# A change to a kernel

A Trainium2 kernel in raw Bass. Each change is traced through the code before it is run; then its result is given, and at the end why.

## The inputs

The reference program's inputs, by name, type and shape:

~~~text
x: float32 [3125, 128]
src: int32 [103125]
dst: int32 [103125]
edge_attr_64: float32 [103125, 64]
L0_gnn_W1: float32 [128, 128]
L0_gnn_b1: float32 [128]
L0_gnn_W2: float32 [128, 128]
L0_gnn_b2: float32 [128]
L1_gnn_W_in: float32 [128, 128]
L1_gnn_b_in: float32 [128]
L1_gnn_W_out: float32 [128, 128]
L1_gnn_b_out: float32 [128]
L1_gnn_w_ih: float32 [384, 256]
L1_gnn_w_hh: float32 [384, 128]
L1_gnn_b_ih: float32 [384]
L1_gnn_b_hh: float32 [384]
L2_gnn_u: float32 [64, 64]
L2_gnn_w1: float32 [256, 256]
L2_gnn_b1: float32 [256]
L2_gnn_w2: float32 [256, 256]
L2_gnn_b2: float32 [256]
L2_gnn_w3: float32 [256, 128]
L2_gnn_b3: float32 [128]
L3_gnn_Ws0: float32 [128, 256]
L3_gnn_Wn0: float32 [128, 256]
L3_gnn_b0: float32 [256]
L3_gnn_Ws1: float32 [256, 128]
L3_gnn_Wn1: float32 [256, 128]
L3_gnn_b1: float32 [128]
~~~

## The kernel

This version passes the check below. Parts that the changes do not touch are left out, as marked.

~~~python
from contextlib import ExitStack
import concourse.bass as bass
from concourse import mybir
F32 = mybir.dt.float32
F32R = mybir.dt.float32r
BF16 = mybir.dt.bfloat16
FP16 = mybir.dt.float16
U8 = mybir.dt.uint8
I32 = mybir.dt.int32
ALU = mybir.AluOpType
ACT = mybir.ActivationFunctionType
AX = mybir.AxisListType
N = 3125
E = 103125
D = 128
DE = 64
LO, HI = 125, 25
# ... lines 18 to 43 left out
CH = 392
NC = 8
NP = CH * NC
# ... lines 47 to 53 stand in the diff
FOLD_AT = (10, 12, 14, 16, 18, 20)
DEG_AT = {52: (0, 20), 62: (20, 24)}
assert LO * HI == N and EPP * LO == E and GP * GE == EPP and NBK * BW == N and NQ * QL == NBK and NE * EW == N and NGP * 2 - 1 == NE
def gnn_program(nc, x, src, dst, edge_attr, p, out):
    with ExitStack() as ctx:
        def sb(name, shape, dt):
            return ctx.enter_context(nc.sbuf_tensor(name, shape, dt))
        def sem(name):
            return ctx.enter_context(nc.semaphore(name))
        counts = sb("counts", [LO, HI, NP], U8)
        xT = sb("xT", [D, NP], F32)
        eaT = sb("eaT", [D, NP], F32)
# ... lines 66 to 89 stand in the diff
        deg_d = nc.dram_tensor("deg_d", [NP], F32).ap()
        row_d = nc.dram_tensor("row_d", [N], F32).ap()
# ... lines 92 to 94 left out
        before = free[:, 0:GP * NS * 2].bitcast(BF16).rearrange("p (g b) -> p g b", g=GP)
# ... lines 96 to 141 left out
        l2w2 = wl1[:, 3 * D:7 * D].rearrange("p (k n) -> p k n", k=2)
# ... lines 143 to 149 stand in the diff
        bias_f = eaT[bias_rows, 0:3 * D]
        bias_part = eaT[bias_rows, 3 * D:6 * D].bitcast(BF16)[:, 0:3 * D]
        bias_bf = wl1[bias_rows, 0:3 * D].bitcast(BF16)[:, 0:3 * D]
        has_edges = eaT[bias_rows, :].bitcast(BF16)[:, 0:NP]
        edge_rows = eaT[bias_rows, :].bitcast(BF16)[:, NP:2 * NP]
# ... lines 155 to 158 left out
        C_BIN, C_BOUT, C_MIN, C_MOUT, C_MID, C_LOW = 22, 23, 24, 25, 26, 27
# ... lines 160 to 166 stand in the diff
        g_bad = small[:, 6:7]
        g_most = small[:, 8:9]
        g_any = small[:, 9:10]
        g_flag = small[0:1, 15:16].bitcast(I32)
        s = {n: sem(n) for n in (
            "edges_in x_in w_in const_made far_made tail_out table_out last_made starts_made idx_made pool_w dve_w act_w "
            "slots_clean list_made list_t list_kept lo_hot key_hot dst_hot unit_made unit_kept ea_made ea_kept deg_t "
# ... lines 174 to 180 stand in the diff
            "next_in sqrt_made row_out g_rounded"
        ).split()}
        g_loaded = [sem(f"g_loaded{k}") for k in range(8)]
        g_rows_in = [sem(f"g_rows_in{k}") for k in range(8)]
# ... lines 185 to 205 left out
        def set_buffer(u, m):
            o, n = 2 * SET_D * CH if u % 2 else (m % 2) * SET_D * CH, SETS[u][1]
# ... lines 208 to 222 stand in the diff
        BACK_BANK = ((4, 5, 6, 7, 4, 5, 6), (7, 7, 7, 7, 7, 7, 7), (4, 5, 6, 7, 4, 5, 6))
        PARTS_OF = ((0, 3, 5, NGR), (0, 3, 5, NGR), (0, 3, 5, NGR), (0, 3, 5, NGR))
# ... lines 225 to 260 left out
        def wait_scaled(eng, i, k):
            eng.wait_ge(s["norm_za" if scaled_by_act(i, k) else "norm_zd"], scaled_count(i, k))
# ... lines 263 to 291 left out
        GENERAL = (("attr", dst), (src, dst), (src, dst), (src, dst), ("ones", src), (dst, src), (src, dst), (src, dst))
        def rounded_before(k):
            return sum(1 for source, target in GENERAL[:k] if not isinstance(source, str))
        def flag_of(eng):
            eng.wait_ge(s["flag_made"], 2)
            return eng.value_load(g_flag, min_val=0, max_val=1)
        def general_sources(pool, k, taken, after):
            source, target = GENERAL[k]
            with pool.If(taken):
                for name, value in after:
                    pool.wait_ge(s[name], value)
                nc.gpsimd.iota(node_no, pattern=[[1, NP]], base=0, channel_multiplier=0,
                               allow_small_or_imprecise_dtypes=True).then_inc(s["g_table_made"], 1)
# ... lines 305 to 314 stand in the diff
                    pool.wait_ge(s["g_used"], j + (EPP * k + 1))
                    pool.dma_start(g_key_i, target.rearrange("(p e) -> p e", p=LO)[:, bass.ds(j, 1)]).then_inc(g_loaded[k], 16)
                    if source == "attr":
                        pool.dma_start(g_rows[:, 0:DE],
                                       edge_attr.rearrange("(p e) f -> p (e f)", p=LO)[:, bass.ds(j * DE, DE)]).then_inc(g_rows_in[k], 16)
# ... lines 320 to 326 left out
        def general_one_hots(dve, k, taken, keep):
            step = 16 if isinstance(GENERAL[k][0], str) else 32
            with dve.If(taken):
                dve.wait_ge(s["g_table_made"], 2 * k + 2)
                with dve.Fori(0, EPP) as j:
                    dve.wait_ge(g_loaded[k], j * step + step)
                    dve.wait_ge(s["g_used"], j + (EPP * k + 1))
                    nc.vector.tensor_copy(g_key, g_key_i).then_inc(s["g_key_made"], 1)
# ... lines 335 to 341 stand in the diff
                    last = keep(c)
                last.then_inc(s["g_kept"], 1)
                dve.wait_ge(s["g_kept"], k + 1)
        def general_products(pe, k, taken, after):
            source = GENERAL[k][0]
            kind, rows = (F32, g_rows) if isinstance(source, str) else (F32R, g_rows_r)
# ... lines 348 to 372 left out
        def _(sp):
# ... lines 374 to 381 left out
            for e in range(NE):
                first = sp.value_load(starts_i[0:1, e:e + 1])
# ... lines 384 to 431 left out
            with sp.If(taken):
# ... lines 433 to 439 stand in the diff
            nc.gpsimd.iota(block_no, pattern=[[1, NS]], base=0, channel_multiplier=0,
# ... lines 441 to 448 stand in the diff
            nc.gpsimd.memset(cols[:, C_EPS:C_EPS + 1], EPS).then_inc(s["const_made"], 1)
            nc.gpsimd.memset(ones_bf, 1.0).then_inc(s["const_made"], 1)
            nc.gpsimd.memset(eaT[:, N:NP], 0.0).then_inc(s["pad_made"], 1)
# ... lines 452 to 463 left out
            for q in range(NQ):
                pool.wait_ge(s["idx_made"], q + 1)
                nc.gpsimd.indirect_dma_start(lists_i[:, q * 2 * SLOTS:(q + 1) * 2 * SLOTS], None, lists_d,
                                             bass.IndirectOffsetOnAxis(list_idx[:QL, q:q + 1], 0)).then_inc(list_in[q], 16)
            pool.wait_ge(s["flag_part"], 1)
# ... lines 469 to 475 stand in the diff
            last.then_inc(s["bias_w_made"], 1)
            taken = flag_of(pool)
            general_sources(pool, 0, taken, [("fold_kept", 2), ("unit_kept", NU), ("ea_kept", NGP)])
# ... lines 479 to 500 stand in the diff
        def _(act):
            def col_load(c, ap, n):
                act.dma_start(cols[0:ap.shape[0] // n, c:c + n], ap.rearrange("(k p) -> p k", k=n)).then_inc(s["w_in"], 16)
# ... lines 504 to 525 left out
            act.dma_start(cols[0:DE, C_U:C_U + 1], p["L2_gnn_u"][0:1, :].rearrange("a f -> f a")).then_inc(s["w_in"], 16)
            col_load(C_BIN, p["L1_gnn_b_in"], 1)
# ... lines 528 to 534 stand in the diff
                    act.wait_ge(s["list_t"], 2 * q + 2)
                    nc.scalar.activation(kept[:, q * QL:(q + 1) * QL, :],
                                         bank[7][:, :].bitcast(BF16)[:, k * 256:(k + 1) * 256].rearrange("p (j c) -> p c j", j=2)[:, 0:QL, :],
                                         ACT.Copy).then_inc(s["list_kept"], 1)
            def odd_list(e):
                first = act.value_load(starts_i[0:1, e:e + 1])
# ... lines 541 to 595 left out
            def widen_set(q, pair, h, u, counting=True):
                c = pair * 2 + h
                m = h * 2 + u // 2
                act.wait_ge(s["set_a_used"], pair * 4 + (16 * q + m + 1))
                nc.scalar.activation(set_buffer(u, m), counts[:, SETS[u][0]:sum(SETS[u]), chunk(c)], ACT.Copy).then_inc(s["set_a_ready"], 1)
                if q < 3 and u == 3 and counting:
                    count_leaving(c + NC * q)
            def rest_of_sum(q, done):
                for pair in range(NC // 2):
                    for h in range(2):
                        for u in (1, 3):
                            if (pair, h, u) not in done:
                                widen_set(q, pair, h, u)
# ... lines 609 to 628 left out
            def keep_back(i, k):
                g, n = GROUPS[k]
                act.wait_ge(s["norm_back"], NGR * i + k + 1)
                nc.scalar.activation(xT[:, g * LO:(g + n) * LO], bank[BACK_BANK[i][k]][:, 0:n * LO], ACT.Copy).then_inc(s["xt_a"], 1)
# ... lines 633 to 688 left out
            widen_set(2, 0, 0, 3, False)
            high_part(0, 6)
# ... lines 691 to 714 stand in the diff
                if c >= 1:
                    act.wait_ge(s["gate_y"], c)
                nc.scalar.activation(tmp[:, 0, :], bank[0][:, 0:CH], ACT.Sigmoid, bias=cols[:, C_BR:C_BR + 1]).then_inc(s["gate_r"], 1)
                act.wait_ge(s["gates_done"], 4 * c + 2)
                nc.scalar.activation(tmp[:, 1, :], bank[1][:, 0:CH], ACT.Sigmoid, bias=cols[:, C_BZ:C_BZ + 1]).then_inc(s["gate_z"], 1)
# ... lines 720 to 796 left out
        def _(dve):
# ... lines 798 to 861 left out
                    nc.vector.tensor_tensor(g_bad[:LO, :], g_bad[:LO, :], g_most[:LO, :], ALU.max).then_inc(s["flag_part"], 1)
# ... lines 863 to 877 left out
            def conv(q, pair, off, u):
                m = off * 3 + u // 2
                dve.wait_ge(s["set_d_used"], pair * 6 + (24 * q + m + 1))
                nc.vector.tensor_copy(set_buffer(u, m), counts[:, SETS[u][0]:sum(SETS[u]), chunk(pair * 2 + off)]).then_inc(s["set_d_ready"], 1)
# ... lines 882 to 885 left out
# ... lines 886 to 892 stand in the diff
            dve.wait_ge(s["flag_made"], 1)
            nc.vector.tensor_scalar(g_flag, bank[3][0:1, 0:1], 0.0, None, ALU.is_gt).then_inc(s["flag_made"], 1)
            taken = flag_of(dve)
            general_one_hots(dve, 0, taken, lambda c: nc.vector.tensor_copy(eaT[0:DE + 1, chunk(c)], bank[c][0:DE + 1, 0:CH]))
            with dve.If(taken):
                dve.wait_ge(s["deg_again"], 32)
                dve.wait_ge(s["sqrt_made"], 1)
                nc.vector.tensor_scalar(in_inv[:, :], dis_col[:, :], 1.0, None, ALU.max).then_inc(s["deg_again"], 1)
                dve.wait_ge(s["deg_again"], 33)
                nc.vector.reciprocal(in_inv[:, :], in_inv[:, :]).then_inc(s["in_ready"], 1)
                nc.vector.tensor_scalar(dis_col[:, :], dis_col[:, :], 1.0, None, ALU.min).then_inc(s["deg_again"], 1)
                nc.vector.tensor_copy(set_buffer(0, 0), counts[:, SETS[0][0]:sum(SETS[0]), chunk(0)]).then_inc(s["deg_again"], 1)
# ... lines 905 to 936 left out
            def neighbour_sum(q, dest, more=None, then=None, unrolled=False, first_last=True, squared=False, early=None):
# ... lines 938 to 944 left out
                    nc.vector.tensor_tensor(kept, bank[off][:, 0:CH], rowb[:, chunk(c)], ALU.mult).then_inc(s["sum_kept"], 1)
# ... lines 946 to 974 left out
            def statistics(i, k):
                g, n = GROUPS[k]
                part = part_of(i, k)
# ... lines 978 to 1011 left out
            def keep_back(i, k):
                g, n = GROUPS[k]
                dve.wait_ge(s["norm_back"], NGR * i + k + 1)
                nc.vector.tensor_copy(xT[:, g * LO:(g + n) * LO], bank[BACK_BANK[i][k]][:, 0:n * LO]).then_inc(s["xt_d"], 1)
# ... lines 1016 to 1018 left out
                nc.vector.tensor_tensor(f_lo[:, g:g + n, :], z_group(i, k), f_hi[:, g:g + n, :].bitcast(F32), ALU.subtract).then_inc(s["f_lo_made"], 1)
# ... lines 1020 to 1022 left out
            def row_there(c):
                if c % 2 == 0 and c < 4:
                    dve.wait_ge(row_in[c // 2], 16)
                if c == 0:
# ... lines 1027 to 1033 stand in the diff
                    nc.vector.tensor_reduce(cols[:, C_LOW:C_LOW + 1], ident[:, BIAS_AT + 2:BIAS_AT + 2 * PARTS:PARTS], AX.X, ALU.add).then_inc(s["masks_made"], 1)
                if c in (2, 3):
                    dve.wait_ge(s["bias_kept"], 1)
# ... lines 1037 to 1068 left out
                nc.vector.scalar_tensor_tensor(wa[:, chunk(c)], tmp[:, 2, :], cols[:, C_B2:C_B2 + 1], xT[:, chunk(c)], ALU.add, ALU.add).then_inc(s["y_made"], 1)
# ... lines 1070 to 1111 left out
            low_part(0, 2, 4)
# ... lines 1113 to 1121 stand in the diff
            nc.vector.tensor_scalar(out_inv[:, :], out_inv[:, :], 1.0, None, ALU.max).then_inc(s["dve_w"], 1)
            dve.wait_ge(s["dve_w"], landed.next())
            nc.vector.reciprocal(out_inv[:, :], out_inv[:, :]).then_inc(s["dve_w"], 1)
# ... lines 1125 to 1177 stand in the diff
                dve.wait_ge(s["deg_again"], 36)
                nc.vector.scalar_tensor_tensor(edge_rows, wb[bias_rows, 0:NP], cols[bias_rows, C_MOUT:C_MOUT + 1], edge_rows, ALU.mult, ALU.add).then_inc(s["deg_again"], 1)
                dve.wait_ge(s["deg_again"], 37)
                nc.vector.tensor_scalar(wb[:, 0:NP], wb[:, 0:NP], 1.0, None, ALU.max).then_inc(s["deg_again"], 1)
# ... lines 1182 to 1191 stand in the diff
                nc.vector.scalar_tensor_tensor(tmp[:, 2, :], bank[3][:, 0:CH], cols[:, C_BHH + 2:C_BHH + 3], tmp[:, 0, :], ALU.add, ALU.mult).then_inc(s["gate_h"], 1)
# ... lines 1193 to 1297 left out
                nc.vector.tensor_tensor(wa[:, chunk(c)], wa[:, chunk(c)], tmp[:, 1 + c % 2, :], ALU.add).then_inc(s["y_made"], 1)
# ... lines 1299 to 1335 left out
        def _(pe):
# ... lines 1337 to 1344 stand in the diff
                for q in range(NQ):
                    mm(bank[q][:QL, 0:1], before[:, g, q * QL:(q + 1) * QL], ones_bf[:LO, :], start=first, stop=final)
                last = mm(bank[5][0:1, 0:NE + 1], ones_bf[:LO, :], before[:, g, 0:NS:BW], start=first, stop=final)
            last.then_inc(s["before_summed"], 1)
            def transpose_lists(q):
                if q:
                    pe.wait_ge(s["list_kept"], 2 * q)
                flat = bank[7][:, :].bitcast(BF16)
# ... lines 1353 to 1417 left out
            pe.wait_ge(s["unit_kept"], NU)
            pe.wait_ge(s["ea_kept"], NGP)
            degrees(HI - 1, HI).then_inc(s["deg_t"], 1)
            pe.nop().then_inc(s["g_used"], 1)
            pe.wait_ge(s["flag_part"], 2)
            mm(bank[3][0:1, 0:1], g_any[:LO, :], mean_w[:LO, 0:1], start=True, stop=True).then_inc(s["flag_made"], 1)
            taken = flag_of(pe)
            general_products(pe, 0, taken, [("fold_kept", 2), ("bias_kept", 1), ("deg_read", 1)])
            def x_group(i):
                g, n = GROUPS[i]
                for h in range(n):
                    last = nc.tensor.transpose(bank[2 + i % 6][:, h * LO:(h + 1) * LO], xn[:, g + h, :], ident[:LO, :LO])
                last.then_inc(s["xt_made"], 1)
            pe.wait_ge(s["x_in"], 16 * HI)
            for i in range(NGR - 1):
                if i == 5:
                    pe.wait_ge(s["deg_read"], 1)
                x_group(i)
            pe.wait_ge(s["dis_ready"], 1)
            nc.tensor.transpose(bank[1][:HI, 0:LO], dis_col[:, :], ident[:LO, :LO]).then_inc(s["row_made"], 1)
            def sum_chunk(q, t, h, between=None):
                for u, (first, n) in enumerate(SETS):
                    if u % 2 == 0:
                        m = h * 3 + u // 2
                        pe.wait_ge(s["set_d_ready"], t * 6 + (24 * q + m + 1))
                    else:
                        m = h * 2 + u // 2
                        pe.wait_ge(s["set_a_ready"], t * 4 + (16 * q + m + 1))
                    if h == 0:
                        pe.wait_ge(s["f_lo_made"], q * NGR + (first + n - 1) // 4 + 1)
                    if u == 0:
                        wait_bank(q, t, h)
                    if u == 3 and between is not None:
                        between(t * 2 + h)
                    rhs = set_buffer(u, m)
                    for k in range(n):
                        mm(bank[h][:, 0:CH], f_hi[:, first + k, :], rhs[:, k, :], start=(first + k == 0), stop=False)
                        last = mm(bank[h][:, 0:CH], f_lo[:, first + k, :], rhs[:, k, :], start=False, stop=(first + k == HI - 1))
                    last.then_inc(s["set_a_used"] if u % 2 else s["set_d_used"], 1)
            def neighbour_sum(q):
                with pe.Fori(0, NC // 2) as t:
                    for h in range(2):
                        sum_chunk(q, t, h)
# ... lines 1461 to 1473 left out
            def spread(bnk, col, n):
                for h in range(n):
                    last = mm(bnk[:, h * LO:(h + 1) * LO], col[:, h:h + 1].to_broadcast([LO, D]), ident[:LO, :LO], start=True, stop=True)
                return last
# ... lines 1478 to 1490 left out
            def back_group(i, k):
                g, n = GROUPS[k]
                wait_scaled(pe, i, k)
                if i == 1 and k == 0:
                    pe.wait_ge(s["bu_made"], 1)
                earlier = [b for b in range(k) if BACK_BANK[i][b] == BACK_BANK[i][k]]
                if earlier:
                    wait_back(pe, i, earlier[-1])
                for h in range(n):
                    last = nc.tensor.transpose(bank[BACK_BANK[i][k]][:, h * LO:(h + 1) * LO], z_group(i, k)[:, h, :], ident[:LO, :LO])
                last.then_inc(s["norm_back"], 1)
# ... lines 1502 to 1523 left out
            with pe.If(taken):
                pe.wait_ge(s["g_redo"], NC + 1)
                for k, (g, n) in enumerate(GROUPS[0:5]):
                    for h in range(n):
                        last = nc.tensor.transpose(bank[NORM_BANK[0][k]][:LO, h * D:(h + 1) * D], norm_columns(0, k, h), ident[:, :])
                    last.then_inc(s["g_redo"], 1)
# ... lines 1530 to 1599 stand in the diff
# ... lines 1600 to 1728 left out
~~~

## The check

Each version is built for the chip and then run in the instruction-level simulator with its race detector on. The run must end, and the outputs must be finite and agree with the reference within bounds. A version can fail by a data race, a semaphore race, a deadlock, NaN or inf, wrong values, a read of memory that it has not written, or a refusal by the build. The simulator fills memory that was never written with NaN and refuses most reads of bytes that still belong to an earlier tile.

## Change 1, to the kernel above

~~~diff
--- before.py
+++ after.py
@@ -47,7 +47,9 @@
 SETS = ((0, 6), (6, 4), (10, 6), (16, 3), (19, 6))
 SET_D, SET_A = 6, 4
 THALF = ((0, 3), (12, 4))
-TROW = 4 * LO + 4
+TW = 128
+TT = 13
+TQ = 3 * 4 * LO + 132
 NS = NBK + 1
 EPS = 1e-5
 X_FROM = 50
@@ -66,24 +68,26 @@
         rowb = sb("rowb", [D, NP], F32)
         wa = sb("wa", [D, HI * D], F32)
         wb = sb("wb", [D, HI * D], F32)
-        f_hi = sb("f_hi", [LO, HI, D], F32R)
-        f_lo = sb("f_lo", [LO, HI, D], F32R)
-        stage = sb("stage", [LO, 2 * NP], F32R)
+        f_hi_all = sb("f_hi", [D, HI, D], F32R)
+        f_lo_all = sb("f_lo", [D, HI, D], F32R)
+        stage_all = sb("stage", [D, 4 * TQ], F32R)
+        f_hi, f_lo, stage = f_hi_all[:LO, :, :], f_lo_all[:LO, :, :], stage_all[:LO, :]
         ident = sb("ident", [128, 128], F32)
         ident_bf = sb("ident_bf", [128, 128], BF16)
+        ident_h = sb("ident_h", [128, 128], FP16)
         mean_w = sb("mean_w", [D, 1], F32)
         cols = sb("cols", [D, 28], F32)
         wl1 = sb("wl1", [D, 12 * D], F32)
         wl3 = sb("wl3", [D, 8 * D], F32)
+        n_small = wl1[:LO, 192:336]
         tmp = sb("tmp", [D, 4, CH], F32)
-        n_small = sb("n_small", [LO, 144], F32)
         dis_col = sb("dis_col", [LO, HI], F32)
         in_inv = sb("in_inv", [LO, HI], F32)
         out_inv = sb("out_inv", [LO, HI], F32)
         small = sb("small", [D, 16], F32)
         ones_bf = small[:, 11:12].bitcast(BF16)[:, 0:1]
         row_junk = tmp[:LO, :, :].rearrange("p a b -> p (a b)").bitcast(U8)[:, 0:NP]
-        f_cur = sb("f_cur", [LO, 2, 2, D], F32R)
+        g_rows_r = sb("g_rows_r", [LO, 2 * D], F32R)[:, :]
         dis_tmp = tmp[:LO, 3, 0:HI]
         bank = [ctx.enter_context(nc.psum_tensor(f"bank{i}", [128, 512], F32)) for i in range(8)]
         feat_d = nc.dram_tensor("feat_d", [N, 2 * D], F32).ap()
@@ -143,7 +147,6 @@
         ws0, wn0 = wl3[:, 0:256], wl3[:, 256:512]
         ws1 = wl3[:, 512:768].rearrange("p (k n) -> p k n", k=2)
         wn1 = wl3[:, 768:1024].rearrange("p (k n) -> p k n", k=2)
-        t_conv = wb[:, HI * D - 13 * (LO + 1):].bitcast(BF16)[:LO, :].rearrange("p (b h d) -> p b h d", b=2, h=13)
         bias_w = wa[:, 12 * D:14 * D].rearrange("p (k n) -> p k n", k=2)
         BIAS_AT, PARTS = 96, 3
         bias_rows = slice(BIAS_AT, BIAS_AT + 2 * PARTS)
@@ -160,7 +163,6 @@
         one_hot = stage[:, 0:NP]
         node_no = stage[:, NP:2 * NP]
         g_rows = tmp[:LO, 0, 0:2 * D]
-        g_rows_r = f_cur[:, 0, :, :].rearrange("p a f -> p (a f)")
         g_idx = small[:LO, 12:13].bitcast(I32)
         g_key_i = small[:LO, 13:14].bitcast(I32)
         g_key = small[:LO, 14:15]
@@ -174,7 +176,7 @@
             "deg_read raw_in raw_t raw_kept xt_made xt_kept f_hi_made f_lo_made nodes_made set_d_ready set_d_used "
             "set_a_ready set_a_used sum_kept fm_done fm_kept fm_more pre_made gate_h norm_t norm_var norm_sd norm_scale "
             "norm_za norm_zd norm_back xt_a xt_d g_redo row_made row_kept dis_ready in_ready out_ready row_counted "
-            "pads_made y_made tile_conv tile_t tile_ev_a tile_ev_d f_cur_made rows_used tsum_kept gates_done gate_r gate_z "
+            "pads_made y_made f_t tile_t tile_ev_a tile_ev_d f_split f_rest rows_used tsum_kept gates_done gate_r gate_z "
             "gate_t gate_n gate_y l2w_in l2_bias l2_h1 l2_a1 l2_h2 l2_a2 l2_y l3_h l3_hk l3_y pad_made l3w_in rowb_sq "
             "bias_w_made bias_kept bias_split fold_made fold_kept masks_made edges_marked ind_made l2_b1 l2_b2 bu_made "
             "flag_part flag_made g_table_made g_key_made g_hot g_used g_kept deg_again g_idx_seen before_made before_summed "
@@ -208,15 +210,47 @@
             return stage[:, o:o + n * CH].rearrange("p (s n) -> p s n", s=n)
         def t_group(half, g):
             return THALF[half][0] + 4 * g, min(4, HI - THALF[half][0] - 4 * g)
-        def t_row(par, g):
-            return (par * 4 + g) * TROW
-        out_row = bank[4:8]
-        def t_bank(g, n):
-            return bank[4 + g][:, :].bitcast(BF16)[:LO, 0:n * 126].rearrange("p (h l) -> p h l", h=n)[:, :, 0:LO]
-        def t_evac_count(half, j, g):
-            return j * 3 + (3 * HI * half + g + 1) if g < 3 else j + 1
-        def t_done_count(half, j, g):
-            return j * THALF[half][1] + (3 * HI * half + g + 1)
+        words = counts[:, :, :].bitcast(FP16)
+        def t_rows(u):
+            return TW if u % TT < TT - 1 else 2 * (NP // 2 - TW * (TT - 1))
+        def t_words(u, hi):
+            a = u % TT * TW
+            if u % TT < TT - 1:
+                return [(slice(0, TW), words[:, hi, a:a + TW])]
+            return [(slice(0, NP // 2 - a), words[:, hi, a:NP // 2])]
+        def t_pieces(u):
+            return ((0, 2 * (u % TT)), (1, 2 * (u % TT) + 1)) if u % TT < TT - 1 else ((0, 2 * (TT - 1)),)
+        def t_pair(u, p):
+            return (THALF[u // TT][0] + 8 * p, (8, 4 + u // TT)[p])
+        def t_bank(u, p):
+            return bank[4 + 2 * (u % 2) + p]
+        def t_bytes(u, p, rows, q):
+            n = t_pair(u, p)[1]
+            return t_bank(u, p)[:, :].bitcast(U8)[rows, 0:n * 252].rearrange("p (h l q) -> p q h l", h=n, q=2)[:, q, :, 0:LO]
+        def t_stage(u, p, rows, q):
+            o, n = u % 2 * 2 * TQ, t_pair(u, p)[1]
+            return stage_all[rows, o:o + 2 * TQ].rearrange("p (q n) -> p q n", q=2)[:, q, p * 8 * LO:(p * 8 + n) * LO].rearrange("p q (h l) -> p q h l", h=n)
+        def t_copies(u, p):
+            if u % TT < TT - 1:
+                return [(t_stage(u, p, slice(0, TW), slice(0, 2)), t_bytes(u, p, slice(0, TW), slice(0, 2)))]
+            m = t_rows(u) // 2
+            return [(t_stage(u, p, slice(q * m, q * m + m), slice(0, 1)), t_bytes(u, p, slice(0, m), slice(q, q + 1))) for q in range(2)]
+        def t_groups(u):
+            return THALF[u // TT][1]
+        F_SETS = [range(4 * j, min(4 * j + 4, 2 * TT - 1)) for j in range(7)]
+        def f_parts(j):
+            a, n = F_SETS[j][0], len(F_SETS[j])
+            if n > 1:
+                return [(slice(0, TW), slice(a, a + n), bank[3][:, 0:n * D].rearrange("p (k f) -> p k f", k=n))]
+            m = f_rows(a) // 2
+            return [(slice(q * m, q * m + m), slice(a, a + 1), bank[3][:m, q * D:(q + 1) * D].rearrange("p (k f) -> p k f", k=1)) for q in range(2)]
+        def f_rows(kt):
+            return t_rows(kt // 2)
+        def f_columns(kt):
+            a = 2 * TW * (kt // 2)
+            if kt < 2 * TT - 2:
+                return [xT[:, a + kt % 2:a + kt % 2 + 2 * TW - 1:2]]
+            return [xT[:, a + q:NP:2] for q in range(2)]
         GROUPS = [(g, min(4, HI - g)) for g in range(0, HI, 4)]
         NGR = len(GROUPS)
         NORM_BANK = ((2, 3, 4, 5, 6, 7, 2), (4, 5, 6, 4, 5, 6, 5), (5, 6, 7, 5, 6, 7, 2), (4, 5, 6, 7, 4, 5, 6))
@@ -305,10 +339,11 @@
                 if isinstance(source, str):
                     nc.gpsimd.memset(g_rows[:, 0:D], 1.0).then_inc(s["g_table_made"], 1)
                 else:
-                    for part, f in enumerate((f_hi, f_lo)):
-                        pool.dma_start(feat_d[:, part * D:(part + 1) * D].rearrange("(h l) f -> l h f", l=LO),
-                                       f[:, :, :].bitcast(F32)).then_inc(g_rows_in[k], 16)
-                    pool.wait_ge(g_rows_in[k], 32)
+                    if k != 5:
+                        for part, f in enumerate((f_hi, f_lo)):
+                            pool.dma_start(feat_d[:, part * D:(part + 1) * D].rearrange("(h l) f -> l h f", l=LO),
+                                           f[:, :, :].bitcast(F32)).then_inc(g_rows_in[k], 16)
+                        pool.wait_ge(g_rows_in[k], 32)
                     nc.gpsimd.nop().then_inc(s["g_table_made"], 1)
                 pool.wait_ge(s["g_table_made"], 2 * k + 2)
                 with pool.Fori(0, EPP) as j:
@@ -335,7 +370,7 @@
                     dve.wait_ge(s["g_key_made"], j + (EPP * k + 1))
                     nc.vector.tensor_scalar(one_hot, node_no.bitcast(F32), g_key, None, ALU.is_equal).then_inc(s["g_hot"], 1)
                     if step == 32:
-                        dve.wait_ge(g_rows_in[k], j * 16 + 48)
+                        dve.wait_ge(g_rows_in[k], j * 16 + (16 if k == 5 else 48))
                         nc.vector.tensor_copy(g_rows_r, g_rows).then_inc(s["g_rounded"], 1)
                 dve.wait_ge(s["g_used"], EPP * (k + 1) + 1)
                 for c in range(NC):
@@ -433,7 +468,7 @@
                 sp.wait_ge(s["g_redo"], R_NODES + 8)
                 for k, (g, n) in enumerate(GROUPS):
                     sp.dma_start(rows_of_out(k), wb[:LO, g * D:(g + n) * D]).then_inc(s["deg_again"], 16)
-                sp.wait_ge(s["deg_again"], 39 + 16 * NGR)
+                sp.wait_ge(s["deg_again"], 40 + 16 * NGR)
         @block.gpsimd
         def _(pool):
             nc.gpsimd.memset(far_row, FAR).then_inc(s["far_made"], 1)
@@ -441,8 +476,9 @@
                            allow_small_or_imprecise_dtypes=True).then_inc(s["const_made"], 1)
             nc.gpsimd.memset(ident[:, :], 0.0).then_inc(s["pool_w"], 1)
             nc.gpsimd.memset(ident_bf[:, :], 0.0).then_inc(s["pool_w"], 1)
-            pool.wait_ge(s["pool_w"], 2)
-            for m in (ident, ident_bf):
+            nc.gpsimd.memset(ident_h[:, :], 0.0).then_inc(s["pool_w"], 1)
+            pool.wait_ge(s["pool_w"], 3)
+            for m in (ident, ident_bf, ident_h):
                 nc.gpsimd.affine_select(out=m[:, :], in_=m[:, :], compare_op=ALU.not_equal, fill=1.0, base=0,
                                         pattern=[[-1, 128]], channel_multiplier=1).then_inc(s["const_made"], 1)
             nc.gpsimd.memset(mean_w[:, :], 1.0 / D).then_inc(s["const_made"], 1)
@@ -469,7 +505,7 @@
             nc.gpsimd.memset(counts[:, :, N:NP], 0).then_inc(s["pad_made"], 1)
             pool.wait_ge(s["w_in"], 14 * 16)
             nc.gpsimd.memset(bias_w, 0.0).then_inc(s["pool_w"], 1)
-            pool.wait_ge(s["pool_w"], 3)
+            pool.wait_ge(s["pool_w"], 4)
             for k, c in enumerate((C_BIN, C_BOUT)):
                 a = BIAS_AT + PARTS * k
                 last = nc.gpsimd.tensor_copy(bias_w[:, k, a:a + PARTS], cols[:, c:c + 1].to_broadcast([D, PARTS]))
@@ -479,22 +515,8 @@
             for q in range(2):
                 general_sources(pool, 1 + q, taken, [("sum_kept", NC * (q + 1)), ("row_counted", NC * (q + 1) + 1 - q), ("f_hi_made", NGR * (q + 1)), ("f_lo_made", NGR * (q + 1))])
             general_sources(pool, 3, taken, [("sum_kept", NC * 3), ("row_counted", HI)])
-            pool.wait_ge(s["f_lo_made"], 3 * NGR)
-            pool.wait_ge(s["f_hi_made"], 3 * NGR)
-            def current(n, h, j):
-                pool.wait_ge(s["rows_used"], n)
-                for part, f in enumerate((f_hi, f_lo)):
-                    tile = f[:, bass.ds(j, 1), :] if not isinstance(j, int) else f[:, j:j + 1, :]
-                    last = nc.gpsimd.tensor_copy(f_cur[:, h, part:part + 1, :], tile)
-                last.then_inc(s["f_cur_made"], 1)
-            for half in range(2):
-                current(HI * half + (2 if half else 1), 0, 0)
-                with pool.Fori(0, HI // 2) as t:
-                    for h in range(2):
-                        j = t * 2 + (h + 1)
-                        current(j + (HI * half + 1), (h + 1) % 2, j)
             for k in (4, 5):
-                general_sources(pool, k, taken, [("tsum_kept", 3), ("g_kept", k)])
+                general_sources(pool, k, taken, [("tsum_kept", NGR), ("g_kept", k)])
             for q in (3, 4):
                 general_sources(pool, 3 + q, taken, [("sum_kept", NC * (q + 1)), ("f_hi_made", NGR * (q + 1)), ("f_lo_made", NGR * (q + 1))])
         @block.scalar
@@ -528,7 +550,7 @@
             col_load(C_BOUT, p["L1_gnn_b_out"], 1)
             act.dma_start(wt["L0_gnn_W1"], p["L0_gnn_W1"]).then_inc(s["w_in"], 16)
             act.dma_start(wt["L0_gnn_W2"], p["L0_gnn_W2"]).then_inc(s["w_in"], 16)
-            act.wait_ge(s["const_made"], 6)
+            act.wait_ge(s["const_made"], 7)
             nc.scalar.activation(small[:, 10:11], mean_w[:, :], ACT.Copy).then_inc(s["act_w"], 1)
             def keep_lists(q):
                 for k, kept in enumerate((lo_list, key_list)):
@@ -691,24 +713,33 @@
             for r in (2 * NC - 1, 2 * NC):
                 act.wait_ge(s["row_counted"], r + 1)
                 count_leaving(r)
-            rest_of_sum(2, ((0, 0, 1), (0, 0, 3)))
-            for k in (0, 2, 4, 6):
-                keep_back(0, k)
-            def keep_rows(half, j, par):
-                for g in range(3):
-                    n = t_group(half, g)[1]
-                    act.wait_ge(s["tile_t"], t_done_count(half, j, g))
-                    nc.scalar.activation(stage[:, t_row(par, g):t_row(par, g) + n * LO].rearrange("p (h l) -> p h l", h=n),
-                                         t_bank(g, n), ACT.Copy).then_inc(s["tile_ev_a"], 1)
-            for half in range(2):
-                keep_rows(half, 0, 0)
-                with act.Fori(0, HI // 2) as t:
-                    keep_rows(half, t * 2 + 1, 1)
-                    keep_rows(half, t * 2 + 2, 0)
-                for g in range(THALF[half][1]):
-                    hi, n = t_group(half, g)
-                    act.wait_ge(s["row_made"], 1 + 3 * half + g + 1)
-                    nc.scalar.activation(wb[:, hi * LO:(hi + n) * LO], out_row[g][:, 0:n * LO], ACT.Copy).then_inc(s["row_kept"], 1)
+            for c in range(NC):
+                if c:
+                    widen_set(2, c // 2, c % 2, 1)
+                    widen_set(2, c // 2, c % 2, 3)
+                if c % 2:
+                    keep_back(0, c - 1)
+            def bytes_to_rows(u):
+                act.wait_ge(s["tile_t"], 2 * u + 1)
+                for to, of in t_copies(u, 0):
+                    last = nc.scalar.activation(to, of, ACT.Copy)
+                last.then_inc(s["tile_ev_a"], 1)
+            def source_tiles(j):
+                act.wait_ge(s["f_t"], j + 1)
+                for rows, tiles, made in f_parts(j):
+                    last = nc.scalar.activation(f_hi_all[rows, tiles, :], made, ACT.Copy)
+                last.then_inc(s["f_split"], 1)
+            bytes_to_rows(0)
+            source_tiles(0)
+            for u in range(2 * TT - 1):
+                if u < TT:
+                    if u % 2:
+                        source_tiles(u // 2 + 1)
+                    else:
+                        g, n = GROUPS[u // 2]
+                        act.wait_ge(s["row_made"], NGR + u // 2 + 1)
+                        nc.scalar.activation(wb[:, g * LO:(g + n) * LO], bank[3][:, 0:n * LO], ACT.Copy).then_inc(s["row_kept"], 1)
+                bytes_to_rows(u + 1)
             nc.scalar.activation(small[:, 1:2], mean_w[:, :], ACT.Sigmoid)
             for c in range(NC):
                 act.wait_ge(s["gates_done"], 4 * c + 1)
@@ -886,7 +917,7 @@
             nc.vector.tensor_reduce(g_most[:LO, :], deg, AX.X, ALU.max).then_inc(s["dve_w"], 1)
             nc.vector.tensor_scalar(in_inv[:, :], deg, 1.0, None, ALU.max).then_inc(s["dve_w"], 1)
             dve.wait_ge(s["dve_w"], landed.next())
-            nc.vector.scalar_tensor_tensor(g_any[:LO, :], g_most[:LO, :], 255.0, g_bad[:LO, :], ALU.is_gt, ALU.max).then_inc(s["flag_part"], 1)
+            nc.vector.scalar_tensor_tensor(g_any[:LO, :], g_most[:LO, :], 120.0, g_bad[:LO, :], ALU.is_gt, ALU.max).then_inc(s["flag_part"], 1)
             dve.wait_ge(s["dve_w"], landed.next())
             nc.vector.reciprocal(in_inv[:, :], in_inv[:, :]).then_inc(s["in_ready"], 1)
             nc.vector.tensor_scalar(dis_col[:, :], deg, 1.0, None, ALU.min).then_inc(s["deg_read"], 1)
@@ -1027,7 +1058,7 @@
                     dve.wait_ge(s["pads_made"], 2)
             def masks_and_biases(c):
                 if c == 0:
-                    dve.wait_ge(s["const_made"], 6)
+                    dve.wait_ge(s["const_made"], 7)
                     for m, a in ((C_MIN, BIAS_AT), (C_MOUT, BIAS_AT + PARTS)):
                         nc.vector.tensor_reduce(cols[:, m:m + 1], ident[:, a:a + PARTS], AX.X, ALU.add)
                     nc.vector.tensor_reduce(cols[:, C_MID:C_MID + 1], ident[:, BIAS_AT:BIAS_AT + 2 * PARTS].rearrange("p (k n) -> p k n", k=2)[:, :, 1:3], AX.XY, ALU.add)
@@ -1113,9 +1144,12 @@
             scaled(0, 6)
             low_part(0, 2, 5)
             low_part(0, 2, 6)
+            def back_in_sum(c):
+                if c in (2, 4, 6):
+                    keep_back(0, c - 1)
             nc.vector.tensor_tensor(cols[:, C_BR:C_BZ + 1], cols[:, C_BIH:C_BIH + 2], cols[:, C_BHH:C_BHH + 2], ALU.add).then_inc(s["dve_w"], 1)
             dve.wait_ge(s["dve_w"], landed.next())
-            neighbour_sum(2, wa, unrolled=True, first_last=False, squared=True)
+            neighbour_sum(2, wa, unrolled=True, first_last=False, squared=True, early=back_in_sum)
             dve.wait_ge(s["row_counted"], HI)
             nc.vector.tensor_scalar(dis_tmp, out_inv[:, :], 1.0, None, ALU.min).then_inc(s["dve_w"], 1)
             dve.wait_ge(s["dve_w"], landed.next())
@@ -1125,53 +1159,51 @@
             dve.wait_ge(s["dve_w"], landed.next())
             nc.vector.tensor_tensor(out_inv[:, :], out_inv[:, :], dis_tmp, ALU.mult).then_inc(s["out_ready"], 1)
             sum_times_factor(3, wa)
-            nc.vector.tensor_scalar(edge_rows, rowb[bias_rows, :], cols[bias_rows, C_MIN:C_MIN + 1], None, ALU.mult).then_inc(s["edges_marked"], 1)
-            for k in (1, 3, 5):
-                keep_back(0, k)
-            dve.wait_ge(s["norm_back"], NGR)
-            dve.wait_ge(s["edges_marked"], 1)
-            for par in range(2):
-                nc.vector.memset(stage[:, t_row(par, 3) + LO:t_row(par, 3) + LO + 1].bitcast(F32), 0.0)
-            def tile_conv(half, j, par):
-                hi0 = THALF[half][0]
-                n = 12 + half
-                at_j = slice(j * LO, j * LO + LO + 1) if isinstance(j, int) else bass.ds(j * LO, LO + 1)
-                last = nc.vector.tensor_copy(t_conv[:, par, 0:12, :], counts[:, hi0:hi0 + 12, at_j])
-                if n > 12:
-                    last = nc.vector.tensor_copy(t_conv[:, par, 12:n, :], counts[:, hi0 + 12:hi0 + n, at_j])
-                last.then_inc(s["tile_conv"], 1)
-            def keep_rows(half, j, par):
-                for g in range(3, THALF[half][1]):
-                    n = t_group(half, g)[1]
-                    dve.wait_ge(s["tile_t"], t_done_count(half, j, g))
-                    nc.vector.tensor_copy(stage[:, t_row(par, g):t_row(par, g) + n * LO].rearrange("p (h l) -> p h l", h=n),
-                                          t_bank(g, n)).then_inc(s["tile_ev_d"], 1)
-            def advance(half, j, par):
-                dve.wait_ge(s["tile_t"], t_done_count(half, j - 1, THALF[half][1] - 1))
-                tile_conv(half, j + 1, 1 - par)
-                keep_rows(half, j, par)
-            for half in range(2):
-                if half:
-                    dve.wait_ge(s["tile_t"], t_done_count(0, HI - 1, 2))
-                tile_conv(half, 0, 0)
-                tile_conv(half, 1, 1)
-                keep_rows(half, 0, 0)
-                with dve.Fori(0, HI // 2 - 1) as t:
-                    advance(half, t * 2 + 1, 1)
-                    advance(half, t * 2 + 2, 0)
-                advance(half, HI - 2, 1)
-                keep_rows(half, HI - 1, 0)
-                dve.wait_ge(s["rows_used"], HI * (half + 1) + 2)
-                spans_of = [slice(hi * LO, (hi + n) * LO) for hi, n in (t_group(half, g) for g in range(THALF[half][1]))]
-                for g, o in enumerate(spans_of):
-                    dve.wait_ge(s["row_kept"], 1 + 3 * half + g + 1)
-                    nc.vector.scalar_tensor_tensor(edge_rows[:, o], wb[bias_rows, o], cols[bias_rows, C_MOUT:C_MOUT + 1],
-                                                   edge_rows[:, o], ALU.mult, ALU.add).then_inc(s["edges_marked"], 1)
-                dve.wait_ge(s["edges_marked"], 4 + 4 * half)
-                for g, o in enumerate(spans_of):
-                    last = nc.vector.tensor_tensor(wb[:, o], bank[g][:, 0:o.stop - o.start], wb[:, o], ALU.mult)
-                last.then_inc(s["tsum_kept"], 1)
-            nc.vector.memset(wb[:, N:NP], 0.0).then_inc(s["tsum_kept"], 1)
+            def bytes_to_rows(u):
+                dve.wait_ge(s["tile_t"], 2 * u + 2)
+                for to, of in t_copies(u, 1):
+                    last = nc.vector.tensor_copy(to, of)
+                last.then_inc(s["tile_ev_d"], 1)
+            def source_tiles(j):
+                dve.wait_ge(s["f_split"], j + 1)
+                for rows, tiles, made in f_parts(j):
+                    last = nc.vector.tensor_tensor(f_lo_all[rows, tiles, :], made, f_hi_all[rows, tiles, :].bitcast(F32), ALU.subtract)
+                last.then_inc(s["f_rest"], 1)
+            def mark_edges(k):
+                g, n = GROUPS[k]
+                a, b = g * LO, (g + n) * LO
+                nc.vector.tensor_scalar(edge_rows[:, a:b if k < NGR - 1 else NP], rowb[bias_rows, a:b if k < NGR - 1 else NP],
+                                        cols[bias_rows, C_MIN:C_MIN + 1], None, ALU.mult).then_inc(s["edges_marked"], 1)
+                dve.wait_ge(s["row_kept"], NGR + k + 1)
+                dve.wait_ge(s["edges_marked"], 2 * k + 1)
+                nc.vector.scalar_tensor_tensor(edge_rows[:, a:b], wb[bias_rows, a:b], cols[bias_rows, C_MOUT:C_MOUT + 1],
+                                               edge_rows[:, a:b], ALU.mult, ALU.add).then_inc(s["edges_marked"], 1)
+            def keep_sums(half):
+                for k in ((0, 1, 2), (3, 4, 5, 6))[half]:
+                    g, n = GROUPS[k]
+                    dve.wait_ge(s["rows_used"], k + 1)
+                    dve.wait_ge(s["edges_marked"], 2 * k + 2)
+                    nc.vector.tensor_tensor(wb[:, g * LO:(g + n) * LO], bank[k % 3 if k < 6 else 3][:, 0:n * LO], wb[:, g * LO:(g + n) * LO], ALU.mult).then_inc(s["tsum_kept"], 1)
+            bytes_to_rows(0)
+            source_tiles(0)
+            for u in range(2 * TT - 1):
+                if u < TT and u % 2:
+                    source_tiles(u // 2 + 1)
+                bytes_to_rows(u + 1)
+                if u == TT - 1:
+                    keep_sums(0)
+                if u % 2 and u // 2 < NGR:
+                    mark_edges(u // 2)
+                if u == 6:
+                    for b in range(4):
+                        nc.vector.memset(stage_all[:, b * TQ + 13 * LO:b * TQ + 13 * LO + 1].bitcast(F32), 0.0)
+                if u == TT + 1:
+                    nc.vector.memset(wb[:, N:NP], 0.0)
+                if u in (TT + 3, TT + 5):
+                    dve.wait_ge(s["edges_marked"], 2 * NGR)
+                    o = slice(0, NP // 2) if u == TT + 3 else slice(NP // 2, NP)
+                    nc.vector.tensor_scalar(has_edges[:, o], edge_rows[:, o], 0.0, None, ALU.is_gt).then_inc(s["ind_made"], 1)
+            keep_sums(1)
             general_one_hots(dve, 4, taken, lambda c: nc.vector.tensor_copy(wb[:, chunk(c)], bank[c][:, 0:CH]))
             with dve.If(taken):
                 nc.vector.tensor_scalar(edge_rows, rowb[bias_rows, :], cols[bias_rows, C_MIN:C_MIN + 1], None, ALU.mult).then_inc(s["deg_again"], 1)
@@ -1182,10 +1214,10 @@
                 dve.wait_ge(s["deg_again"], 38)
                 nc.vector.reciprocal(wb[:, 0:NP], wb[:, 0:NP]).then_inc(s["deg_again"], 1)
                 dve.wait_ge(s["deg_again"], 39)
+                nc.vector.tensor_scalar(has_edges, edge_rows, 0.0, None, ALU.is_gt).then_inc(s["deg_again"], 1)
+                dve.wait_ge(s["deg_again"], 40)
             general_one_hots(dve, 5, taken,
                              lambda c: nc.vector.tensor_tensor(wb[:, chunk(c)], bank[c][:, 0:CH], wb[:, chunk(c)], ALU.mult))
-            dve.wait_ge(s["tsum_kept"], 3)
-            nc.vector.tensor_scalar(has_edges, edge_rows, 0.0, None, ALU.is_gt).then_inc(s["ind_made"], 1)
             for c in range(NC):
                 dve.wait_ge(s["gates_done"], 4 * c + 3)
                 dve.wait_ge(s["gate_r"], c + 1)
@@ -1337,8 +1369,7 @@
             mm = nc.tensor.matmul
             pe.nop().then_inc(s["set_d_used"], 2)
             pe.nop().then_inc(s["set_a_used"], 1)
-            pe.nop().then_inc(s["rows_used"], 2)
-            pe.wait_ge(s["const_made"], 6)
+            pe.wait_ge(s["const_made"], 7)
             for g in range(GP):
                 pe.wait_ge(s["before_made"], g + 1)
                 first, final = g == 0, g == GP - 1
@@ -1530,70 +1561,86 @@
                 pe.wait_ge(s["g_redo"], R_TILES + 8)
             for k in (5, 6):
                 node_group(0, k, "y_made", NC)
-            neighbour_sum(2)
-            general_products(pe, 3, taken, [("sum_kept", 3 * NC)])
-            for k in range(NGR):
-                back_group(0, k)
+            def back_in_sum(c):
+                if c:
+                    if c - 1 < 4:
+                        wait_scaled(pe, 0, c + 1)
+                    back_group(0, c - 1)
+            for c in range(NC):
+                sum_chunk(2, c // 2, c % 2, back_in_sum)
+            general_products(pe, 3, taken, [("sum_kept", 3 * NC), ("xt_a", 4), ("xt_d", 3)])
+            def transpose_pair(u, p):
+                hi, n = t_pair(u, p)
+                for h in range(n):
+                    for rows, of in t_words(u, hi + h):
+                        last = nc.tensor.transpose(t_bank(u, p)[:, :].bitcast(FP16)[rows, h * 126:h * 126 + LO], of, ident_h[:LO, :LO])
+                last.then_inc(s["tile_t"], 1)
+            def source_tiles(j):
+                columns = [of for kt in F_SETS[j] for of in f_columns(kt)]
+                for i, of in enumerate(columns):
+                    last = nc.tensor.transpose(bank[3][:f_rows(F_SETS[j][0]) // (1 if len(F_SETS[j]) > 1 else 2), i * D:(i + 1) * D], of, ident[:, :])
+                last.then_inc(s["f_t"], 1)
+            def sum_group(u, g):
+                n = t_group(u // TT, g)[1]
+                w = n * LO + n % 2
+                pe.wait_ge(s["tile_ev_a" if g < 2 else "tile_ev_d"], u + 1)
+                if u == TT:
+                    if g < 3:
+                        pe.wait_ge(s["tsum_kept"], g + 1)
+                    else:
+                        pe.wait_ge(s["row_kept"], 2 * NGR)
+                rows = t_rows(u)
+                for q, kt in t_pieces(u):
+                    o = (u % 2 * 2 + q) * TQ + g * 4 * LO
+                    rhs = stage_all[:rows, o:o + w]
+                    mm(bank[g][:, 0:w], f_hi_all[:rows, kt, :], rhs, start=(kt == 0), stop=False)
+                    last = mm(bank[g][:, 0:w], f_lo_all[:rows, kt, :], rhs, start=False, stop=(kt == 2 * TT - 2))
+                if u % TT == TT - 1:
+                    last.then_inc(s["rows_used"], 1)
+            for p in range(2):
+                transpose_pair(0, p)
             wait_back_all(pe, 0)
-            pe.wait_ge(s["f_lo_made"], 3 * NGR)
-            def transpose_group(half, j, par, g):
-                hi0 = THALF[half][0]
-                hi, n = t_group(half, g)
-                if g == 0:
-                    pe.wait_ge(s["tile_conv"], j + (HI * half + 1))
-                flat = bank[4 + g][:, :].bitcast(BF16)
-                for h in range(n):
-                    last = nc.tensor.transpose(flat[:LO, h * 126:h * 126 + LO], t_conv[:, par, hi - hi0 + h, 0:LO], ident_bf[:LO, :LO])
-                last.then_inc(s["tile_t"], 1)
-            def sum_group(half, par, g, first, final):
-                n = t_group(half, g)[1]
-                w = n * LO + n % 2
-                rhs = stage[:, t_row(par, g):t_row(par, g) + w]
-                mm(bank[g][:, 0:w], f_cur[:, par, 0, :], rhs, start=first, stop=False)
-                return mm(bank[g][:, 0:w], f_cur[:, par, 1, :], rhs, start=False, stop=final)
-            def step(half, j, par, first=False, final=False):
-                pe.wait_ge(s["f_cur_made"], j + (HI * half + 1))
-                for g in range(THALF[half][1]):
-                    pe.wait_ge(s["tile_ev_d" if g == 3 else "tile_ev_a"], t_evac_count(half, j, g))
-                    if not final:
-                        transpose_group(half, j + 1, 1 - par, g)
-                    last = sum_group(half, par, g, first, final)
-                last.then_inc(s["rows_used"], 1)
-            for half in range(2):
-                if half:
-                    pe.wait_ge(s["tsum_kept"], 1)
-                for g in range(THALF[half][1]):
-                    transpose_group(half, 0, 0, g)
-                step(half, 0, 0, first=True)
-                step(half, 1, 1)
-                with pe.Fori(1, HI // 2) as t:
-                    step(half, t * 2, 0)
-                    step(half, t * 2 + 1, 1)
-                step(half, HI - 1, 0, final=True)
-                pe.wait_ge(s["out_ready"], 1)
-                for g in range(THALF[half][1]):
-                    hi, n = t_group(half, g)
-                    spread(out_row[g], out_inv[:, hi:hi + n], n).then_inc(s["row_made"], 1)
-            pe.wait_ge(s["tsum_kept"], 3)
+            source_tiles(0)
+            for u in range(2 * TT):
+                if u < TT:
+                    if u % 2:
+                        pe.wait_ge(s["row_kept"], NGR + u // 2 + 1)
+                        source_tiles(u // 2 + 1)
+                    else:
+                        if u == 0:
+                            pe.wait_ge(s["out_ready"], 1)
+                        pe.wait_ge(s["f_rest"], u // 2 + 1)
+                        g, n = GROUPS[u // 2]
+                        spread(bank[3], out_inv[:, g:g + n], n).then_inc(s["row_made"], 1)
+                for g in range(t_groups(u)):
+                    if u + 1 < 2 * TT and g < 2:
+                        transpose_pair(u + 1, g)
+                    sum_group(u, g)
             for k in (4, 5):
-                general_products(pe, k, taken, [])
+                general_products(pe, k, taken, [("tsum_kept", NGR)])
             def input_gates(c, g):
                 mm(bank[g][:, 0:CH], wt[f"wih{2 * g}"], wa[:, chunk(c)], start=True, stop=False)
                 mm(bank[g][:, 0:CH], wt[f"wih{2 * g + 1}"], wb[:, chunk(c)], start=False, stop=False)
                 if g < 2:
                     mm(bank[g][:, 0:CH], wt[f"whh{g}"], xT[:, chunk(c)], start=False, stop=False)
                 if g == 0 and c == 0:
-                    pe.wait_ge(s["ind_made"], 1)
+                    pe.wait_ge(s["ind_made"], 2)
                 mm(bank[g][:, 0:CH], bias_bf[:, g * D:(g + 1) * D], has_edges[:, chunk(c)], start=False, stop=True).then_inc(s["gates_done"], 1)
             for c in range(NC):
                 if c:
                     pe.wait_ge(s["gate_r"], c)
+                else:
+                    pe.wait_ge(s["tsum_kept"], 4)
                 input_gates(c, 0)
                 if c:
                     pe.wait_ge(s["gate_z"], c)
+                else:
+                    pe.wait_ge(s["tsum_kept"], 5)
                 input_gates(c, 1)
                 if c:
                     pe.wait_ge(s["gate_h"], c)
+                else:
+                    pe.wait_ge(s["tsum_kept"], 7)
                 mm(bank[3][:, 0:CH], wt["whh2"], xT[:, chunk(c)], start=True, stop=True).then_inc(s["gates_done"], 1)
                 if c:
                     pe.wait_ge(s["gate_t"], c)
~~~

### Trace

1. Diff, in order.
   - Constants: TW, TT=13, TQ=1500+132=1632.
   - Buffers: f_hi, f_lo and stage grow to 128 partitions, `ident_h` is added, `n_small` moves into wl1, and `g_rows_r` replaces `f_cur`.
   - `t_conv` is dropped, and semaphores f_t, f_split and f_rest replace others.
   - New helpers view counts as FP16 words and place bytes in stage.
   - The general path skips the feat_d dump for k=5. sp's deg_again base becomes 40, and const_made becomes 7.
   - Pool's `current` loops are removed.
   - ACT: keep_back moves inside the sum, then come bytes_to_rows, source_tiles and row copies from bank 3.
   - DVE: threshold 120, back_in_sum, mark_edges, keep_sums, has_edges halves.
   - PE: back_in_sum, transpose_pair, source_tiles, sum_group, spread in bank 3, new gate waits.

2. Space. Per partition, stage goes from 6272 to 6528 words (+1024 B), ident_h adds 256 B, n_small gives back 576 B, and f_cur (2048 B) becomes 1024 B. The net is -320 B. `n_small = wl1[:LO, 192:336]` lies after bias_bf (words 0 to 191) and before l2w2 (word 384). Its other users are in left-out lines.

3. Are the FP16 word transposes exact? The output starts at h*126, which is even, and has 125 elements. The Trainium skill's PSUM page says a 2-byte transpose writes slots in pairs and pads an odd last one with zero. Slot 125 is therefore zeroed and nothing else is hit. For n=8, 1008 of 1024 halves are used. With degree at most 120 the high byte is at most 0x78, below the fp16 inf/NaN exponent 0x7C, so the new threshold covers the fast path.

4. Indices.
   - Half 0 covers hi 0..11 as 8+4, and half 1 covers 12..24 as 8+5.
   - Unit 0 rows are words 0..127. Byte q is node 2w+q, and `f_columns(kt)` takes xT[0+q::2], which matches.
   - Middle unit 6 uses words 768..895 and kt 12, 13, with columns from 1536, which matches.
   - Unit 12 has 1568-1536=32 words, so t_rows is 64. Copies put q=0 on partitions 0..31 and q=1 on 32..63, and `f_parts(6)` uses the same split with m=32.
   - Group 3 of half 1 reads 1500..1625. Column 1625 is set by the memset at u==6, before later tile_ev_d increments on DVE's FIFO queue.

5. Does overwriting f_hi race with sum 2? PE issues source_tiles(0) after all sum chunks, and matmuls complete in program order. ACT waits `f_t` >= 1 and DVE waits `f_split`. In the general path k=5 reads feat_d as k=3 left it, and `16 if k == 5` matches the missing 32. That closes.

6. rows_used and tsum_kept. rows_used gains 3 at u=12 and 4 at u=25, and DVE waits k+1 for k=0..6. tsum_kept gains 3 then 4, which is NGR=7. At u=13 PE waits tsum_kept 1, 2, 3 for banks 0..2. These counts fit. deg_again gains one increment in the If, and sp's base goes from 39 to 40, which fits.

7. row_made. The groups are range(0,25,4), so NGR=7. ACT at u=0 has `act.wait_ge(s["row_made"], NGR + u // 2 + 1)`, i.e. 8. PE at u=0 issues `spread(...).then_inc(s["row_made"], 1)` once. What is the value before it? The printed earlier increment is the transpose of dis_col into bank 1, which gives 1. Other increments could stand in left-out lines, so the base has to be settled from the passing code.

8. Base from the removed lines. Old ACT waited `1 + 3 * half + g + 1` on row_made: 2, 3, 4 in half 0 and 5..8 in half 1, just before reading `out_row[g]` after PE's spread. PE incremented once per group, 3+4=7 in all. With a base of 7 the waits for 2..4 would have been met long before the spread. ACT's only other recent wait was on tile_t, which precedes the spread, so the read of banks 4..6 would have raced with PE and the check would have failed. The passing version therefore fixes the base at 1, in agreement with the printed transpose. Old DVE waits on row_kept, `1 + 3 * half + g + 1`, fix that base at 1 in the same way: a higher base would let DVE read wb before ACT wrote it.

9. Does the diff add six increments to either semaphore ahead of the loop? Its only row_made increment is the spread in PE's u loop (u=0,2,...,12), and its only row_kept increment is ACT's copy in the matching loop. None comes earlier, and unchanged lines cannot change their count. The base remains 1 for both.

10. First trips with numbers.
    - PE runs source_tiles(0), waits out_ready and f_rest 1, and spreads, so row_made is 2. It then runs transposes for unit 1 and sum_group(0, g), whose tile_ev waits of 1 are met.
    - ACT has done bytes_to_rows(0) and source_tiles(0). At u=0 it waits for row_made >= 8 and stays at 2.
    - PE at u=1 executes `pe.wait_ge(s["row_kept"], NGR + u // 2 + 1)`, i.e. 8. row_kept is 1, and only blocked ACT could raise it.
    - DVE does bytes_to_rows(1), then at u=1 source_tiles(1) waits f_split 2, which also depends on ACT.
    All three stop, and the second spread is never issued. Even if ACT passed once, row_kept would be 2 against 8.

11. Remaining places. The last PE wait `2 * NGR` is 14, while the total would be 8, the same offset. Gate waits on tsum_kept 4, 5 and 7 fit keep_sums. ind_made 2 fits the two halves at u=16 and 18. The back_in_sum bank reuse depends on left-out scaled_count and wait_back lines, and no fault shows in the print.

12. Weighing. Layout, exactness and space hold. The row_made and row_kept thresholds sit six above what the counts reach, on every schedule, and the stall comes at the first trips of the new tile loop. The forecast is a hang there; the residual doubt is the left-out lines that hold other uses of the two semaphores.

Verdict before the run: it deadlocks (chance of passing: 8 in 100).

### Result

The version deadlocked.

~~~text
DeadlockException: Deadlock detected!
simulate(): machine quiescent with 55 timeline(s) still parked — deadlock:
  core 0 I-10543: parked on SemWait { wait: SyncWait { sync_type: semaphore, id: 155, ant_name: Some("row_kept"), wait_mode: sem_ge_imm, wait_value: Some(8), wait_reg: None }, receive_overhead_ns: 29 }
  core 0 I-10561
~~~

## Why change 1 failed

Another version passed the same check. Against the failing version (the hunks that bear on the fault; 2 others are left out):

~~~diff
--- before.py
+++ after.py
@@ -737,7 +737,7 @@
                         source_tiles(u // 2 + 1)
                     else:
                         g, n = GROUPS[u // 2]
-                        act.wait_ge(s["row_made"], NGR + u // 2 + 1)
+                        act.wait_ge(s["row_made"], 1 + u // 2 + 1)
                         nc.scalar.activation(wb[:, g * LO:(g + n) * LO], bank[3][:, 0:n * LO], ACT.Copy).then_inc(s["row_kept"], 1)
                 bytes_to_rows(u + 1)
             nc.scalar.activation(small[:, 1:2], mean_w[:, :], ACT.Sigmoid)
@@ -1174,7 +1174,7 @@
                 a, b = g * LO, (g + n) * LO
                 nc.vector.tensor_scalar(edge_rows[:, a:b if k < NGR - 1 else NP], rowb[bias_rows, a:b if k < NGR - 1 else NP],
                                         cols[bias_rows, C_MIN:C_MIN + 1], None, ALU.mult).then_inc(s["edges_marked"], 1)
-                dve.wait_ge(s["row_kept"], NGR + k + 1)
+                dve.wait_ge(s["row_kept"], 1 + k + 1)
                 dve.wait_ge(s["edges_marked"], 2 * k + 1)
                 nc.vector.scalar_tensor_tensor(edge_rows[:, a:b], wb[bias_rows, a:b], cols[bias_rows, C_MOUT:C_MOUT + 1],
                                                edge_rows[:, a:b], ALU.mult, ALU.add).then_inc(s["edges_marked"], 1)
@@ -1588,7 +1589,7 @@
                     if g < 3:
                         pe.wait_ge(s["tsum_kept"], g + 1)
                     else:
-                        pe.wait_ge(s["row_kept"], 2 * NGR)
+                        pe.wait_ge(s["row_kept"], 1 + NGR)
                 rows = t_rows(u)
                 for q, kt in t_pieces(u):
                     o = (u % 2 * 2 + q) * TQ + g * 4 * LO
@@ -1604,7 +1605,7 @@
             for u in range(2 * TT):
                 if u < TT:
                     if u % 2:
-                        pe.wait_ge(s["row_kept"], NGR + u // 2 + 1)
+                        pe.wait_ge(s["row_kept"], 1 + u // 2 + 1)
                         source_tiles(u // 2 + 1)
                     else:
                         if u == 0:
~~~

The new tile loop takes the starting count of `row_made` and `row_kept` as `NGR` = 7, but it is 1. PE's first `spread(bank[3], ...)` raises `row_made` from 1 to 2. ACT at u=0 asks for `NGR + u // 2 + 1` = 8, so it never makes the copy that increments `row_kept`. PE at u=1 then asks for `row_kept` >= 8 while it holds 1, and the second spread lies behind that wait. This is likely I-10543; the message prints `row_kept` and 8, but no engine. DVE stops in `source_tiles(1)`, which needs `f_split` 2 from ACT.

The rule comes from the code and the message: a wait is met only if its increments can be issued without it. The base of 1 follows from the printed `dis_col` transpose for `row_made`, and from the removed waits `1 + 3 * half + g + 1` for both semaphores.

The repair writes 1 for `NGR` in the ACT wait, in DVE's `mark_edges` wait and in both PE waits (`1 + NGR`, `1 + u // 2 + 1`). ACT then waits for 2, which the first spread gives, and PE for 2, which ACT's copy gives. That cures the cycle. Changing the ACT wait alone would leave PE at 8 against 2 (not run).

A chip would hang too: the Trainium skill's page on debugging hangs names unsatisfiable semaphore waits as a cause.

The trace in hindsight. The forecast was right. Steps 7 to 10 decided it: step 8 took the base of 1 from the removed waits, and step 10 gave PE at u=1 waiting for `row_kept` 8, the semaphore and value in the message. Recounted: waits of 8 and 14 against reachable 2 and 8, six too high each time. Step 8 inferred the starting counts because lines between are left out; the replaced waits in the passing version settle them. Step 11 left `wait_scaled` and the `wait_back` lines open; step 2 left the other users of `n_small` open. The hunks printed above touch neither, but two hunks of the passing version are left out, so the print does not settle whether either needed a change.

To carry over. When a rewrite rebases waits on a semaphore that earlier phases also raise, recover its starting count from printed increments and the replaced waits, then run the first trip on every engine with that number.
